# A change to a kernel

A Trainium2 kernel in raw Bass. Each change is traced through the code before it is run; then its result is given, and at the end why.

## The inputs

From the reference program:

~~~python
kernel_name = 'mk_decoder_preln_d1_seqx_r8_f1b4e3'
~~~

The reference program's inputs, by name, type and shape:

~~~text
x: float32 [32, 128, 128]
ctx_1024: float32 [32, 128, 128]
L0_attn_Wq: float32 [128, 128]
L0_attn_bq: float32 [128]
L0_attn_Wk: float32 [128, 128]
L0_attn_bk: float32 [128]
L0_attn_Wv: float32 [128, 128]
L0_attn_bv: float32 [128]
L0_attn_Wo: float32 [128, 128]
L0_attn_bo: float32 [128]
L0_xattn_Wq: float32 [128, 128]
L0_xattn_bq: float32 [128]
L0_xattn_Wk: float32 [128, 128]
L0_xattn_bk: float32 [128]
L0_xattn_Wv: float32 [128, 128]
L0_xattn_bv: float32 [128]
L0_ffn_centroids: float32 [8, 128]
L0_ffn_w1: float32 [8, 128, 512]
L0_ffn_b1: float32 [8, 512]
L0_ffn_w2: float32 [8, 512, 128]
L0_ffn_b2: float32 [8, 128]
L0_ffn_gamma: float32 [8, 128]
L0_ffn_beta: float32 [8, 128]
~~~

## The kernel

This version passes the check below. Parts that the changes do not touch are left out, as marked.

~~~python
import numpy as np
import concourse.bass as bass
from concourse import mybir
from contextlib import ExitStack
def preln_decoder_kernel(nc, T, out):
    F32 = mybir.dt.float32
    BF16 = mybir.dt.bfloat16
    I32 = mybir.dt.int32
    U32 = mybir.dt.uint32
    ALU = mybir.AluOpType
    ACT = mybir.ActivationFunctionType
    AX = mybir.AxisListType
    ds = bass.ds
    B, S, D = T["x"].shape
    E, _, F = T["w1"].shape
    H, HD = 16, 8
    G = 4
    NG = B // G
    GS = G * S
# ... lines 20 to 24 left out
    NTILE = B * S // 128 + E - 1
    NTC = NTILE + 1
# ... lines 27 to 29 left out
    SELF_SCALE = 1.0 / float(np.sqrt(D))
    HEAD_SCALE = 1.0 / float(np.sqrt(HD))
# ... lines 32 to 38 left out
    with ExitStack() as stack:
        def sb(name, shape, dt=F32):
            return stack.enter_context(nc.sbuf_tensor(name, shape, dt))
# ... lines 42 to 66 left out
        moments = [sb(f"moments_{i}", [128, G, 2]) for i in range(3)]
        var_eps = [sb(f"var_eps_{i}", [128, G]) for i in range(3)]
        rstd = [sb(f"rstd_{i}", [128, G]) for i in range(3)]
        centred = sb("centred", [128, GS])
# ... lines 71 to 98 left out
        x2 = sb("x2", [128, 2 * GS])
        feats = sb("feats", [128, GS])
        feats_t = sb("feats_t", [128, GS])
        var2 = sb("var2", [128, G])
        rstd2 = sb("rstd2", [128, G])
        pay = sb("pay", [128, G, PAY])
        aff = sb("aff", [128, B, E])
        aff_max = sb("aff_max", [128, G])
        aff_exp = sb("aff_exp", [128, G])
# ... lines 108 to 113 stand in the diff
        all_ones = sb("all_ones", [128, 128], BF16)
        tile_expert = sb("tile_expert", [128, NTC], I32)
        gather_idx = sb("gather_idx", [128, NTC], I32)
        scatter_idx = sb("scatter_idx", [128, NTC], I32)
        room = {"q": [q_stack[:, :].bitcast(F32), 0], "k": [k_stack[:, :].bitcast(F32), 0]}
        def carve(which, n, dt=F32):
            words = n if dt == F32 or dt == I32 else n // 2
            ap, at0 = room[which]
            room[which][1] = at0 + words
            assert at0 + words <= H * GS
            piece = ap[:, at0:at0 + words]
            return piece if dt == F32 else piece.bitcast(dt)
        ffn_row = [carve("q", PAY) for _ in range(RING)]
        ffn_row_t = [carve("k", D) for _ in range(2)]
        ffn_hid = [carve("q", F) for _ in range(2)]
        ffn_relu = [carve("q", F) for _ in range(2)]
        ffn_y = [carve("q", D) for _ in range(2)]
        ffn_out = [x_in[:, (E + n) * D:(E + n + 1) * D] for n in range(RING)]
        beta_cols = self_room[:, 0:E * 128]
# ... lines 133 to 138 stand in the diff
        s2_bank = ps("s2_bank", [128, 1024])
        pv_bank = ps("pv_bank", [128, 1024])
        self_bank = ps("self_bank", [128, 512])
        cross_bank = ps("cross_bank", [128, 512])
        hmax_bank = s1_bank[:, 512:576].bitcast(BF16)
        AFF = 896
        names = """x_loaded ctx_loaded qk_loaded vo_loaded cross_loaded ffn_loaded consts_made sel_made
            ln0_stats ln0_moments ln0_var ln0_rstd ln0_centred xn_ready
            ln1_stats ln1_moments ln1_var ln1_rstd ln1_centred xn2_ready
            ln2_stats ln2_moments ln2_var ln2_rstd ln2_centred feats_ready
            xn_transposed xn_t_ready q_done q_ready k_done k_ready v_done v_ready scores_done scores_ready
            topk_step neg_max_ready self_exp probs_ready inv_ready probs_n_ready probs_transposed probs_t_ready
            attn_done x_bo_ready x1_ready x1_bv_ready
            xn2_transposed xn2_t_ready xq_done xq_ready xq_rest_ready xq_part1 xq_split xq_stored xq_stacked
            ctx_transposed ctx_t_ready xk_done xk_ready xk_rest_ready xk_part1 xk_split xk_stored xk_stacked xv_done xv_ready ones_made
            s1_done s1_max hmax_step hmax_split hmax_transposed hmax_t_ready s2_done s2_exp pv_done
            wsum_inv_ready attended_ready x2_ready
# ... lines 156 to 162 stand in the diff
        s = {n: sem(n) for n in names}
        row_gathered = [sem(f"row_gathered_{r}") for r in range(RING)]
        row_scattered = [sem(f"row_scattered_{r}") for r in range(RING)]
        block = stack.enter_context(nc.Block())
        N_QK = 16 * 4
        N_VO = 16 * 4
        N_CROSS = 16 * 9
        N_FFN = 16 * (2 * E + 2)
        def wait_alone(eng, semaphore, n):
            eng.wait_ge(semaphore, n)
            if not isinstance(n, int):
                eng.nop(nofuse=True)
        def at(t, start, n, p=128):
            return t[0:p, ds(start, n)]
        def grouped(ap):
            return ap.rearrange("p (g n) -> p g n", g=G)
        def spread(ap, shape):
            return ap.to_broadcast(shape)
        def passes(eng, run):
            for g in range(-3, 2):
                run(g)
            with eng.Fori(2, NG - 4) as g:
                run(g)
            for g in range(NG - 4, NG + 1):
                run(g)
        def stages(g):
            if not isinstance(g, int):
                return True, True, True, True
# ... lines 191 to 196 stand in the diff
        eb = lambda ap: ap.rearrange("p (e b) -> p e b", b=B)
        chosen = carve("k", B * E)
        most = carve("k", B)
        counts = carve("k", 2 * E * B)
        running = carve("k", E * B)
        per_expert = carve("k", E)
        passed = carve("k", E * B)
        tiles_of = carve("k", E)
        tiles_end = carve("k", E)
        shift_of = carve("k", E)
        ones_f = carve("k", E * B)
        slot = carve("k", B)
# ... lines 209 to 215 stand in the diff
        expert_f = carve("k", NTC)
# ... lines 217 to 223 stand in the diff
                step[0] += 1
# ... lines 225 to 231 stand in the diff
            link(dve.tensor_tensor(be(chosen), aff[:, :, :], spread(most.rearrange("p (b a) -> p b a", a=1), [128, B, E]),
                                   ALU.is_equal))
            link(dve.tensor_scalar(per_expert, iota_f[:, 0:E], -1.0, float(E), ALU.mult, ALU.add))
            link(dve.tensor_tensor(be(chosen), be(chosen), spread(per_expert.rearrange("p (a e) -> p a e", a=1), [128, B, E]),
                                   ALU.mult))
            link(dve.tensor_reduce(most, be(chosen), AX.X, ALU.max))
            link(dve.tensor_tensor(onehot.rearrange("p (e b) -> p b e", b=B), be(chosen),
                                   spread(most.rearrange("p (b a) -> p b a", a=1), [128, B, E]), ALU.is_equal))
            dve.memset(ones_f, 1.0).then_inc(s["onehot_ready"], 1)
            dve.wait_ge(s["counts_done"], 1)
            link(dve.tensor_copy(counts, s1_bank[:, 0:2 * E * B]))
            total = counts[:, E * B:2 * E * B]
            dve.wait_ge(s["onehot_ready"], 1)
            link(dve.tensor_tensor_scan(running, ones_f, total, 0.0, ALU.mult, ALU.add))
            link(dve.tensor_reduce(per_expert, eb(total), AX.X, ALU.add))
            link(dve.tensor_scalar(chosen[:, 0:B], iota_f[:, 0:B], 128.0, None, ALU.mult))
            link(dve.tensor_tensor(eb(passed), spread(per_expert.rearrange("p (e a) -> p e a", a=1), [128, E, B]),
                                   spread(chosen[:, 0:B].rearrange("p (a b) -> p a b", a=1), [128, E, B]), ALU.is_gt))
            link(dve.tensor_reduce(tiles_of, eb(passed), AX.X, ALU.add))
            link(dve.tensor_tensor_scan(tiles_end, ones_f[:, 0:E], tiles_of, 0.0, ALU.mult, ALU.add))
            link(dve.tensor_tensor(shift_of, tiles_end, tiles_of, ALU.subtract))
            link(dve.scalar_tensor_tensor(shift_of, shift_of, 128.0, per_expert, ALU.mult, ALU.add))
            link(dve.tensor_tensor(shift_of, shift_of, eb(running)[:, :, B - 1], ALU.subtract))
            link(dve.tensor_tensor(running, running, total, ALU.subtract))
            link(dve.tensor_tensor(running, running, counts[:, 0:E * B], ALU.add))
            link(dve.tensor_tensor(eb(running), eb(running), spread(shift_of.rearrange("p (e a) -> p e a", a=1), [128, E, B]),
                                   ALU.add))
# ... lines 259 to 296 stand in the diff
                step(t // RING, t % RING)
            with eng.Fori(1, NTILE // RING) as i:
                for r in range(RING):
                    step(i, r)
            for t in range(NTILE // RING * RING, last):
                step(t // RING, t % RING)
        def tile(i, r, ahead):
            t = RING * i + r + ahead
            return t, (r + ahead) % RING, not isinstance(i, int) or 0 <= t < NTILE
        def expert_of(eng, t):
            col = tile_expert[0:1, t:t + 1] if isinstance(t, int) else tile_expert[0:1, ds(t, 1)]
# ... lines 308 to 320 stand in the diff
            pe.wait_ge(s["experts_ready"], 1)
            pe.wait_ge(s["b1_ready"], E)
            pe.wait_ge(s["w1_scaled"], E)
            def step(i, r):
                t, k, there = tile(i, r, 1)
                if there:
# ... lines 327 to 330 left out
                    pe.transpose(cross_bank[:, 0:128], ffn_row[k][:, 0:D], ident[:, :]).then_inc(s["row_transposed"], 1)
# ... lines 332 to 342 left out
                if there:
# ... lines 344 to 348 left out
                    for c in range(FC):
                        m = pe.matmul(bank[:, 0:D], ffn_relu[k % 2][:, c * 128:(c + 1) * 128],
                                      at(w2, e * (FC * D) + c * D, D), start=c == 0, stop=c == FC - 1)
                    m.then_inc(s["y_done"], 1)
            tiles(pe, step, -1, NTILE + 1)
        def ffn_vector(dve):
            def step(i, r):
                t, k, there = tile(i, r, 1)
                if there:
# ... lines 358 to 362 left out
                    dve.tensor_tensor(by_chunk(ffn_hid[k % 2]), by_chunk(s1_bank[:, (k % 2) * F:(k % 2 + 1) * F]),
                                      spread(at(b1_cols, e * FC, FC).rearrange("p (c a) -> p c a", a=1), [128, FC, 128]),
                                      ALU.add).then_inc(s["hid_ready"], 1)
                t, k, there = tile(i, r, 0)
                if there:
# ... lines 368 to 370 left out
                    dve.tensor_tensor(ffn_y[k % 2], bank[:, 0:D], at(b2_rows, e * D, D), ALU.add).then_inc(s["y_biased"], 1)
# ... lines 372 to 375 left out
                    dve.scalar_tensor_tensor(ffn_out[k], ffn_y[k % 2], ffn_row[k][:, 2 * D:2 * D + 1], ffn_row[k][:, D:2 * D],
                                             ALU.mult, ALU.add).then_inc(s["result_ready"], 1)
            tiles(dve, step, -1, NTILE)
        def ffn_scalar(act):
            def step(i, r):
                t, k, there = tile(i, r, 1)
                if there:
# ... lines 383 to 385 left out
                    act.activation(ffn_row_t[k % 2], cross_bank[:, 0:128], ACT.Copy).then_inc(s["row_t_ready"], 1)
                t, k, there = tile(i, r, 2)
                if there:
                    e = expert_of(act, t)
                    if not isinstance(i, int) or t >= 2:
                        act.wait_ge(s["hid_done"], t - 1)
                    act.activation(ffn_w1[k % 2], at(w1, e * F, F), ACT.Copy).then_inc(s["w1_picked"], 1)
                t, k, there = tile(i, r, 0)
                if there:
                    act.wait_ge(s["hid_ready"], t + 1)
# ... lines 396 to 410 stand in the diff
                    pool.indirect_dma_start(out=ffn_row[k], out_offset=None, in_=rows,
                                            in_offset=bass.IndirectOffsetOnAxis(ap=gather_idx[:, t:t + 1].bitcast(U32), axis=0))\
                        .then_inc(row_gathered[k], 16)
                if old >= 0:
                    pool.indirect_dma_start(out=out_rows,
                                            out_offset=bass.IndirectOffsetOnAxis(ap=scatter_idx[:, old:old + 1].bitcast(U32), axis=0),
# ... lines 417 to 422 left out
        def _(sp):
            def load_x(g):
                sp.dma_start(grouped(at(x_in, (g % 4) * GS, GS)),
# ... lines 426 to 440 left out
            def store(g, name, parts, scratch, reads):
                for a in range(NPART):
# ... lines 443 to 446 left out
                    sp.dma_start(scratch[:, a, :, :], parts[:, a, :]).then_inc(s[name + "_stored"], 16)
            def stack_parts(g, name, scratch, stacked, pieces):
# ... lines 449 to 453 left out
                for row, a, n in pieces:
                    src = scratch[:, a:a + n, :, :].rearrange("h c d t -> (c d) h t")
                    dst = stacked[row * HD:(row + n) * HD, ds(half(g) * H * GS, H * GS)]
                    sp.dma_start(dst.rearrange("p (h t) -> p h t", h=H), src).then_inc(s[name + "_stacked"], 16)
            def load_biases():
                wait_alone(sp, s["attn_done"], NG)
                wait_alone(sp, s["x_bo_ready"], NG)
                sp.dma_start(b1_cols[:, :], T["b1_t"]).then_inc(s["ffn_loaded"], 16)
                sp.dma_start(b2_rows, T["b2"].rearrange("e d -> (e d)").partition_broadcast(128)).then_inc(s["ffn_loaded"], 16)
            def run(g):
                has_f, has_c, has_e, has_s = stages(g)
                if isinstance(g, int) and g + 5 < NG:
# ... lines 466 to 469 left out
                if not isinstance(g, int) or 0 <= g + 1 < NG:
                    stack_parts(g + 1, "xk", k_scratch, k_stack, K_PIECES)
                    stack_parts(g + 1, "xq", q_scratch, q_stack, Q_PIECES)
                if not isinstance(g, int) or 0 < g + 3 < NG:
# ... lines 474 to 478 left out
                if isinstance(g, int) and g == NG - 3:
                    load_biases()
                if has_f:
                    wait_alone(sp, s["pay_ready"], g)
# ... lines 483 to 487 left out
            def load_ffn():
                for e in range(E):
                    sp.dma_start(at(w1, e * F, F), T["w1"][e, :, :]).then_inc(s["ffn_loaded"], 16)
                    sp.dma_start(at(w2, e * FC * D, FC * D).rearrange("p (c d) -> p c d", c=FC),
                                 T["w2"][e, :, :].rearrange("(c p) d -> p c d", c=FC)).then_inc(s["ffn_loaded"], 16)
            for g in range(-3, NG - 5):
# ... lines 494 to 496 left out
            with sp.Fori(NG - 5, NG - 3) as g:
                run(g)
            for g in range(NG - 3, NG):
                run(g)
            run(NG)
        def norm_stats(dve, n, src, base, g, ready, count):
# ... lines 503 to 505 left out
            for b in range(G):
                dve.bn_stats(stats[n][:, b, :], at(src, base + b * S, S)).then_inc(s[f"ln{n}_stats"], 1)
        def norm_moments(dve, n, g):
            for b in range(G):
                wait_alone(dve, s[f"ln{n}_stats"], G * g + b + 1)
                dve.bn_aggr(moments[n][:, b, :], stats[n][:, b, :]).then_inc(s[f"ln{n}_moments"], 1)
            dve.wait_ge(s[f"ln{n}_moments"], G * g + G)
            dve.tensor_scalar(var_eps[n][:, :], moments[n][:, :, 1], EPS, None, ALU.add).then_inc(s[f"ln{n}_var"], 1)
        def norm_rstd(pool, n, g):
            wait_alone(pool, s[f"ln{n}_var"], g + 1)
            pool.tensor_tensor(rstd[n][:, :], var_eps[n][:, :], minus_half[:, :], ALU.pow).then_inc(s[f"ln{n}_rstd"], 1)
        def norm_apply(pool, n, g, src, centred_buf, dst, done):
            shape = [128, G, S]
            pool.tensor_tensor(grouped(centred_buf), grouped(src), spread(moments[n][:, :, 0:1], shape),
                               ALU.subtract).then_inc(s[f"ln{n}_centred"], 1)
            wait_alone(pool, s[f"ln{n}_centred"], g + 1)
            wait_alone(pool, s[f"ln{n}_rstd"], g + 1)
            pool.tensor_tensor(grouped(dst), grouped(centred_buf),
                               spread(rstd[n][:, :].rearrange("p (g a) -> p g a", a=1), shape),
                               ALU.mult).then_inc(s[done], 1)
        @block.gpsimd
        def _(pool):
# ... lines 528 to 534 left out
            def later_constants():
                pool.memset(head_sel[:, :, :], 0.0).then_inc(s["consts_made"], 1)
                pool.memset(xv[:, :], 1.0).then_inc(s["ones_made"], 1)
                pool.memset(hmax_parts[:, :], 0.0).then_inc(s["ones_made"], 1)
                pool.memset(earlier[:, :], 1.0).then_inc(s["consts_made"], 1)
                pool.memset(all_ones[:, :], 1.0).then_inc(s["consts_made"], 1)
                pool.iota(iota_i[:, :], pattern=[[1, 128]], base=0, channel_multiplier=0).then_inc(s["consts_made"], 1)
                pool.iota(place_i[:, :], pattern=[[0, 1]], base=1, channel_multiplier=1).then_inc(s["consts_made"], 1)
                wait_alone(pool, s["consts_made"], 10)
# ... lines 544 to 549 stand in the diff
                    if i > 0:
                        wait_alone(pool, s["sel_made"], i)
                    pool.affine_select(out=head_sel[:, :, :], in_=head_sel[:, :, :], compare_op=ALU.not_equal, fill=1.0,
                                       base=-H * i, pattern=[[-1, H], [0, 128]], channel_multiplier=1)\
                        .then_inc(s["sel_made"], 1)
            def split_rest(g, name, full, rest, parts):
                wait_alone(pool, s[name + "_ready"], 2 * g + 2)
                if name == "xq":
                    wait_alone(pool, s["xk_split"], g + 1)
                elif later(g, 1):
                    wait_alone(pool, s["xq_split"], g)
                pool.tensor_tensor(rest[:, :], full[:, :], parts[:, 0, :], ALU.subtract).then_inc(s[name + "_rest_ready"], 1)
            def split_last(g, name, rest, parts):
                wait_alone(pool, s[name + "_part1"], g + 1)
                pool.tensor_tensor(parts[:, 2, :], rest[:, :], parts[:, 1, :], ALU.subtract).then_inc(s[name + "_split"], 1)
            def add_attended(g, j):
                n = G * g + j
                wait_alone(pool, s["attended_ready"], n + 1)
                pool.tensor_tensor(at(x2, half(g) * GS + j * S, S), at(x1_bv, (g % 4) * GS + j * S, S),
                                   attended[:, (j % 2) * S:(j % 2 + 1) * S], ALU.add).then_inc(s["x2_ready"], 1)
            def first_norm(h):
# ... lines 571 to 575 left out
                norm_apply(pool, 0, h, at(x_in, (h % 4) * GS, GS), centred[:, :], xn[:, :], "xn_ready")
            def scale_w1(e):
                wait_alone(pool, s["b1_done"], e + 1)
                pool.tensor_scalar(w1[:, e * F:(e + 1) * F], w1[:, e * F:(e + 1) * F], gamma_t[:, e:e + 1], 1.0,
                                   ALU.mult, ALU.mult).then_inc(s["w1_scaled"], 1)
            def run(g):
                has_f, has_c, has_e, has_s = stages(g)
                f, e, h = g - 1, g + 2, g + 3
                if isinstance(g, int) and g == NG - 1:
# ... lines 585 to 589 left out
                if has_f:
                    add_attended(f, 3)
                if not isinstance(g, int) or 0 <= e - 1 < NG:
                    split_last(e - 1, "xq", rest, xq_parts)
                if has_e:
                    if later(e, 1):
                        wait_alone(pool, s["x1_ready"], e)
                    pool.tensor_tensor(grouped(x_bo[:, :]), grouped(at(x_in, (e % 4) * GS, GS)),
                                       spread(bo_rows[:, :].rearrange("p (a n) -> p a n", a=1), [128, G, S]),
                                       ALU.add).then_inc(s["x_bo_ready"], 1)
                    split_rest(e, "xk", xk, rest, xk_parts)
                if has_c:
                    if later(g, 2):
                        wait_alone(pool, s["pay_ready"], g - 1)
                    add_attended(g, 0)
                if has_e:
                    split_last(e, "xk", rest, xk_parts)
                if has_f:
# ... lines 608 to 620 stand in the diff
                if has_f:
                    pool.tensor_tensor(var2[:, :], rstd[2][:, :], rstd[2][:, :], ALU.mult).then_inc(s["rstd2_step"], 1)
                    wait_alone(pool, s["rstd2_step"], 3 * f + 1)
                    pool.tensor_tensor(rstd2[:, :], var2[:, :], moments[2][:, :, 1], ALU.mult).then_inc(s["rstd2_step"], 1)
                    wait_alone(pool, s["rstd2_step"], 3 * f + 2)
                    pool.tensor_scalar(var2[:, :], rstd2[:, :], 1.0, EPS, ALU.mult, ALU.add).then_inc(s["rstd2_step"], 1)
                    wait_alone(pool, s["rstd2_step"], 3 * f + 3)
# ... lines 628 to 634 stand in the diff
                    add_attended(g, 2)
                if isinstance(g, int) and g == NG - 1:
                    for expert in range(E // 2, E):
                        scale_w1(expert)
                if has_e:
                    pool.tensor_tensor(grouped(at(x1_bv, (e % 4) * GS, GS)), grouped(x1[:, :]),
                                       spread(xbv_rows[:, :].rearrange("p (a n) -> p a n", a=1), [128, G, S]),
                                       ALU.add).then_inc(s["x1_bv_ready"], 1)
                if has_f:
                    wait_alone(pool, s["rstd2_ready"], f + 1)
                    pool.tensor_tensor(pay[:, :, 0:D], grouped(feats[:, :]),
                                       spread(rstd2[:, :].rearrange("p (g a) -> p g a", a=1), [128, G, S]),
                                       ALU.mult).then_inc(s["pay_ready"], 1)
                if not isinstance(g, int) or h + 1 < NG:
# ... lines 649 to 660 left out
        def _(dve):
# ... lines 662 to 665 left out
            def topk(g, r):
                for b in range(G):
# ... lines 668 to 670 left out
                    elif r > 0:
                        wait_alone(dve, s["topk_step"], 32 * g + 8 * (r - 1) + 4 + b + 1)
                    dve.max(best8[:, b, r, :], at(src, b * S, S)).then_inc(s["topk_step"], 1)
                for b in range(G):
                    src = scores if r == 0 else left
                    wait_alone(dve, s["topk_step"], 32 * g + 8 * r + b + 1)
                    dve.match_replace(at(left, b * S, S), best8[:, b, r, :], at(src, b * S, S), TAKEN)\
# ... lines 678 to 684 left out
            def hmax_split(g, j):
# ... lines 686 to 689 left out
                parts = [hmax_parts[:, i * 128 + a * H:i * 128 + (a + 1) * H] for a in range(2)]
                maxima = neg_hmax[:, i * H:(i + 1) * H]
                dve.tensor_copy(parts[0], maxima).then_inc(s["hmax_step"], 1)
                dve.wait_ge(s["hmax_step"], n + 1)
                dve.tensor_tensor(parts[1], maxima, parts[0], ALU.subtract).then_inc(s["hmax_split"], 1)
            def normalise(g, j):
# ... lines 696 to 702 left out
                dve.tensor_tensor(attended[:, i * S:(i + 1) * S].rearrange("p (h d) -> p h d", d=HD), pv[:, :, 0:HD],
                                  spread(wsum_inv[:, :].rearrange("p (h a) -> p h a", a=1), [128, H, HD]),
                                  ALU.mult).then_inc(s["attended_ready"], 1)
            def next_maxima(g, j, u):
                g2, j2 = (g, j + 1) if j + 1 < G else (g + 1, 0)
                if isinstance(g2, int) and not 0 <= g2 < NG:
# ... lines 709 to 713 left out
            def expert_bias(g, n):
                if isinstance(g, int) and NG - 2 <= g < NG:
                    expert = (g - (NG - 2)) * (E // 2) + n
# ... lines 717 to 720 left out
                    dve.tensor_tensor(place, self_bank[:, 0:F].rearrange("p (c n) -> p c n", c=FC)[:, :, 0], place, ALU.add).then_inc(s["b1_ready"], 1)
            def run(g):
                has_f, has_c, has_e, has_s = stages(g)
                f, e, h = g - 1, g + 2, g + 3
                if isinstance(g, int) and g == NG - 2:
                    dve.wait_ge(s["attn_done"], NG)
                    dve.tensor_copy(beta_cols.rearrange("p (e n) -> p e n", e=E),
                                    spread(beta_t[:, :].rearrange("p (e a) -> p e a", a=1), [128, E, 128]))\
                       .then_inc(s["beta_made"], 1)
                if not isinstance(g, int) or h + 1 < NG:
                    first_norm(h + 1)
                if isinstance(g, int) and g == -3:
                    dve.wait_ge(s["vo_loaded"], N_VO)
                    dve.tensor_copy(bv_cols[:, :], spread(bv_col[:, 0:1], [128, 128])).then_inc(s["bv_made"], 1)
                    dve.wait_ge(s["wvo_done"], 1)
                    dve.tensor_copy(wvo_t[:, :], cross_bank[:, 0:D]).then_inc(s["wvo_ready"], 1)
                    dve.tensor_copy(bvo_rows[:, :], cross_bank[:, D:2 * D]).then_inc(s["wvo_ready"], 1)
# ... lines 738 to 740 left out
                if has_f:
                    normalise(f, 3)
                if has_e:
# ... lines 744 to 746 left out
                    dve.tensor_scalar(neg_max[:, :], best8[:, :, 0, 0], -SELF_SCALE, None, ALU.mult)\
# ... lines 748 to 752 left out
                if has_e:
# ... lines 754 to 756 left out
                    for b in range(G):
                        dve.wait_ge(s["self_exp"], G * e + b + 1)
                        dve.scalar_tensor_tensor(at(probs, b * S, S), at(left, b * S, S), TAKEN, at(expd, b * S, S),
                                                 ALU.is_equal, ALU.mult, accum_out=prob_sum[:, b:b + 1])\
# ... lines 761 to 766 left out
                    for b in range(G):
                        dve.tensor_scalar(at(probs_n, b * S, S), at(probs, b * S, S), prob_inv[:, b:b + 1], 0.0,
                                          ALU.mult, ALU.max).then_inc(s["probs_n_ready"], 1)
                expert_bias(g, 0)
                if has_c:
                    normalise(g, 0)
                    next_maxima(g, 1, 0)
                if has_f:
                    norm_stats(dve, 2, x2, half(f) * GS, f, "x2_ready", G * g)
# ... lines 776 to 781 stand in the diff
                    dve.wait_ge(s["attn_done"], e + 1)
                    dve.wait_ge(s["x_bo_ready"], e + 1)
                    if later(e, 1):
                        dve.wait_ge(s["x1_bv_ready"], e)
                    dve.tensor_tensor(x1[:, :], cross_bank[:, :], x_bo[:, :], ALU.add).then_inc(s["x1_ready"], 1)
                    norm_stats(dve, 1, x1, 0, e, "x1_ready", e + 1)
# ... lines 788 to 796 left out
                if has_s:
# ... lines 798 to 801 left out
                    dve.tensor_tensor(grouped(at(v, half(h) * GS, GS)), grouped(self_bank[:, :]),
                                      spread(bvo_rows[:, :].rearrange("p (a n) -> p a n", a=1), [128, G, S]),
                                      ALU.add).then_inc(s["v_ready"], 1)
                if has_f:
# ... lines 806 to 816 left out
                if has_f:
# ... lines 818 to 827 left out
                if has_f:
                    dve.wait_ge(s["aff_exp_ready"], g)
                    dve.tensor_scalar(aff_den[:, :], aff_exp[:, :], 1.0, None, ALU.add).then_inc(s["aff_den_ready"], 1)
                expert_bias(g, 3)
                if has_f:
# ... lines 833 to 839 left out
        def _(act):
# ... lines 841 to 847 left out
            def evacuate(dst, bank, done, count, ready, bias=None):
                act.wait_ge(s[done], count)
                if bias is None:
                    act.activation(dst, bank, ACT.Copy).then_inc(s[ready], 1)
                else:
                    act.activation(dst, bank, ACT.Identity, bias=bias_cols[:, bias:bias + 1]).then_inc(s[ready], 1)
            def exps(g, j, u):
# ... lines 855 to 858 left out
                act.activation(weights[:, u, :], s2_bank[:, (u % 2) * GS:(u % 2 + 1) * GS], ACT.Exp,
                               scale=HEAD_SCALE).then_inc(s["s2_exp"], 1)
# ... lines 861 to 865 left out
            def part0(g, name, parts, bias):
                act.activation(parts[:, 0, :], cross_bank[:, :], ACT.Identity, bias=bias_cols[:, bias:bias + 1])\
                   .then_inc(s[name + "_ready"], 1)
            def part1(g, name, rest, parts):
                act.wait_ge(s[name + "_rest_ready"], g + 1)
                act.activation(parts[:, 1, :], rest[:, :], ACT.Copy).then_inc(s[name + "_part1"], 1)
            def run(g):
                has_f, has_c, has_e, has_s = stages(g)
                e, h = g + 2, g + 3
                def step(n, before, after):
# ... lines 876 to 879 left out
                    after()
                    g2, j2 = (g, n // 2 + 1) if n // 2 + 1 < G else (g + 1, 0)
                    if n % 2 == 1 and has_c and not (isinstance(g2, int) and not 0 <= g2 < NG):
                        hmax_out(g2, j2)
                def context():
# ... lines 885 to 887 left out
                    if has_e:
                        evacuate(ctx_t[:, :], cross_bank[:, :], "ctx_transposed", e + 1, "ctx_t_ready")
                def keys_and_weights():
                    if not isinstance(g, int) or 0 <= e - 1 < NG:
                        part1(e - 1, "xq", rest, xq_parts)
                    if has_e:
# ... lines 894 to 896 left out
                        evacuate(xk[:, :], cross_bank[:, :], "xk_done", e + 1, "xk_ready", 3)
# ... lines 898 to 901 left out
                        for b in range(G):
                            act.activation(at(expd, b * S, S), at(scores, b * S, S), ACT.Exp, bias=neg_max[:, b:b + 1],
                                           scale=SELF_SCALE).then_inc(s["self_exp"], 1)
                def values():
                    if has_e:
# ... lines 907 to 909 left out
                        act.activation(at(xv, (e % 4) * G * H * HC, G * H * HC)
                                       .rearrange("p (n c) -> p n c", c=HC)[:, :, 0:HD],
                                       cross_bank[:, :].rearrange("p (n c) -> p n c", c=HD), ACT.Copy)\
# ... lines 913 to 919 left out
                def probs_out():
                    if has_e:
                        evacuate(probs_t[:, :], cross_bank[:, :], "probs_transposed", e + 1, "probs_t_ready")
# ... lines 923 to 931 left out
                def feats_out():
                    if has_f:
                        evacuate(feats_t[:, :], cross_bank[:, :], "feats_transposed", g, "feats_t_ready")
                def xn2_out():
                    if has_e:
                        evacuate(xn2_t[:, :], cross_bank[:, :], "xn2_transposed", e + 1, "xn2_t_ready")
                def cross_queries():
                    if has_e:
# ... lines 940 to 942 left out
                        evacuate(xq[:, :], cross_bank[:, :], "xq_done", e + 1, "xq_ready", 2)
                        part0(e, "xq", xq_parts, 2)
                def affinity_exp():
                    if has_f:
# ... lines 947 to 949 left out
                        act.activation(aff_exp[:, :], aff_max[:, :], ACT.Exp, scale=-1.0).then_inc(s["aff_exp_ready"], 1)
# ... lines 951 to 965 left out
        def _(pe):
            def transposed(src, bank, g, ready, count, done):
                pe.wait_ge(s[ready], count)
                for b in range(G):
                    m = pe.transpose(bank[:, b * S:(b + 1) * S], src(b), ident[:, :])
                m.then_inc(s[done], 1)
# ... lines 972 to 974 left out
            def stack_at(g, j, h):
                return half(g) * H * GS + h * GS + j * S
            def s1(g, j, u):
# ... lines 978 to 985 left out
                for i in range(4):
                    o = stack_at(g, j, 4 * u + i)
                    m = pe.matmul(s1_bank[:, (u % 2) * GS + i * S:(u % 2) * GS + (i + 1) * S], at(q_stack, o, S),
                                  at(k_stack, o, S), start=True, stop=True)
                m.then_inc(s["s1_done"], 1)
            def s2(g, j, u):
# ... lines 992 to 996 left out
                for i in range(4):
                    o = stack_at(g, j, 4 * u + i)
                    to = s2_bank[:, (u % 2) * GS + i * S:(u % 2) * GS + (i + 1) * S]
                    pe.matmul(to, at(k_stack, o, S), at(q_stack, o, S), start=True, stop=False)
# ... lines 1001 to 1008 left out
            def pv(g, j, u):
# ... lines 1010 to 1017 left out
                for i in range(4):
                    h = u * 4 + i
                    m = pe.matmul(pv_bank[:, (j % 2) * 512 + h * HC:(j % 2) * 512 + (h + 1) * HC],
                                  weights[:, u, i * S:(i + 1) * S],
                                  at(xv, (g % 4) * G * H * HC + (j * H + h) * HC, HC), start=True, stop=True)
                m.then_inc(s["pv_done"], 1)
            def run(g):
                has_f, has_c, has_e, has_s = stages(g)
                e, h, f = g + 2, g + 3, g - 1
                def step(n, before, after):
# ... lines 1028 to 1030 left out
                    ahead = not isinstance(g2, int) or 0 <= g2 < NG
                    if has_c and u == 0:
                        s2(g, j, u)
                        s2(g, j, u + 1)
                    if ahead and has_c:
                        for w in (u, u + 1):
                            s1(g2, j2, w)
# ... lines 1038 to 1046 stand in the diff
                        pv(g, j, u + 1)
                def context():
                    if isinstance(g, int) and g == -2:
                        pe.wait_ge(s["cross_loaded"], N_CROSS)
                        pe.wait_ge(s["wvo_ready"], 2)
                    if has_e:
                        pe.wait_ge(s["ctx_loaded"], 16 * (e + 1))
                        if later(e, 1):
                            pe.wait_ge(s["xq_ready"], 2 * e)
                        transposed(lambda b: ctx_in[:, b * S:(b + 1) * S], cross_bank, e, "consts_made", 10,
                                   "ctx_transposed")
                def cross_keys():
                    if has_e:
                        project(cross_bank, xwk_t, ctx_t, "ctx_t_ready", e + 1, "xk_done")
                def cross_values():
                    if has_e:
                        pe.wait_ge(s["xk_ready"], 2 * e + 2)
                        for b in range(G):
                            m = pe.matmul(cross_bank[:, b * D:(b + 1) * D], ctx_t[:, b * S:(b + 1) * S], xwv_t[:, :],
# ... lines 1066 to 1075 left out
                def probs_rows():
                    if has_e:
                        pe.wait_ge(s["xv_ready"], e + 1)
                        transposed(lambda b: probs_n[:, b * S:(b + 1) * S], cross_bank, e, "probs_n_ready", G * e + G,
                                   "probs_transposed")
                def attention():
                    if has_e:
                        pe.wait_ge(s["probs_t_ready"], e + 1)
                        pe.wait_ge(s["v_ready"], e + 1)
                        for b in range(G):
                            m = pe.matmul(cross_bank[:, b * D:(b + 1) * D], probs_t[:, b * S:(b + 1) * S],
                                          at(v, half(e) * GS + b * D, D), start=True, stop=True)
# ... lines 1088 to 1096 left out
                            m = pe.matmul(self_bank[:, b * S:(b + 1) * S], q_t[:, b * S:(b + 1) * S],
                                          k_t[:, b * S:(b + 1) * S], start=True, stop=True)
                        m.then_inc(s["scores_done"], 1)
                def feats_rows():
                    if has_f:
                        if has_e:
# ... lines 1103 to 1109 stand in the diff
                        pe.wait_ge(s["scores_ready"], h + 1)
                        if isinstance(h, int) and h == 0:
                            pe.wait_ge(s["wvo_ready"], 2)
                        for b in range(G):
                            m = pe.matmul(self_bank[:, b * D:(b + 1) * D], xn_t[:, b * S:(b + 1) * S], wvo_t[:, :],
                                          start=True, stop=True)
                        m.then_inc(s["v_done"], 1)
                def affinities():
                    if has_f:
# ... lines 1119 to 1125 left out
                def xn2_rows():
                    if has_e:
                        pe.wait_ge(s["x1_ready"], e + 1)
                        if has_f:
                            pe.wait_ge(s["feats_t_ready"], f + 1)
                        transposed(lambda b: xn2[:, b * S:(b + 1) * S], cross_bank, e, "xn2_ready", e + 1,
                                   "xn2_transposed")
                def cross_queries():
                    if has_e:
                        project(cross_bank, xwq_t, xn2_t, "xn2_t_ready", e + 1, "xq_done")
                def expert_bias(n):
                    if isinstance(g, int) and NG - 2 <= g < NG:
                        expert = (g - (NG - 2)) * (E // 2) + n
# ... lines 1139 to 1152 left out
                if isinstance(g, int) and g == -3:
                    pe.wait_ge(s["vo_loaded"], N_VO)
                    pe.matmul(cross_bank[:, 0:D], wv[:, :], wo_t[:, :], start=True, stop=True)
                    pe.wait_ge(s["bv_made"], 1)
                    pe.matmul(cross_bank[:, D:2 * D], bv_cols[:, :], wo_t[:, :], start=True, stop=True)\
# ... lines 1158 to 1201 left out
~~~

## The check

Each version is built for the chip and then run in the instruction-level simulator with its race detector on. The run must end, and the outputs must be finite and agree with the reference within bounds. A version can fail by a data race, a semaphore race, a deadlock, NaN or inf, wrong values, a read of memory that it has not written, or a refusal by the build. The simulator fills memory that was never written with NaN and refuses most reads of bytes that still belong to an earlier tile.

## Change 1, to the kernel above

~~~diff
--- before.py
+++ after.py
@@ -108,6 +108,7 @@
         aff_den = sb("aff_den", [128, G])
         iota_i = sb("iota_i", [128, 128], I32)
         iota_f = sb("iota_f", [128, 128])
+        iota_bf = sb("iota_bf", [128, 128], BF16)
         place_i = sb("place_i", [128, 1], I32)
         place_f = sb("place_f", [128, 1])
         earlier = sb("earlier", [128, 128], BF16)
@@ -133,6 +134,7 @@
         ffn_w1 = [self_room[:, E * 128 + n * F:E * 128 + (n + 1) * F] for n in range(2)]
         b2_rows = x_in[:, 0:E * D]
         lo_hot = carve("k", B * 128, BF16)
+        apart = self_room[:, 8 * GS:8 * GS + 8 * 128]
         hi_hot = carve("k", B * 2 * NTC, BF16)
         onehot = carve("k", E * B, BF16)
         s1_bank = ps("s1_bank", [128, 1024])
@@ -156,7 +158,7 @@
             feats_transposed feats_t_ready aff_done aff_ready aff_max_ready aff_exp_ready aff_den_ready alpha_ready
             rstd2_step rstd2_ready base_ready pay_ready pay_stored bv_made xk_zeroed xq_zeroed wvo_done wvo_ready
             beta_made b1_done b1_ready w1_scaled iota_made
-            route_step onehot_ready counts_done slots_ready tok_done tok_ready experts_ready
+            route_step onehot_ready counts_done slots_ready lo_ready apart_ready lo_hot_made tok_done tok_ready experts_ready
             row_transposed row_t_ready hid_done hid_ready w1_picked relu_ready
             y_done y_biased result_ready
             """.split()
@@ -191,6 +193,10 @@
             return 0 <= g - 1, 0 <= g < NG, 0 <= g + 2 < NG, g + 3 < NG
         def half(g):
             return g % 2
+        def last_group(g):
+            return isinstance(g, int) and g == NG - 1
+        def feats_count(f):
+            return f + G if last_group(f) else f + 1
         def later(g, first):
             return not isinstance(g, int) or g >= first
         be = lambda ap: ap.rearrange("p (b e) -> p b e", e=E)
@@ -209,7 +215,8 @@
         slot_i = carve("k", B, I32)
         hi_i = carve("k", B, I32)
         lo_i = carve("k", B, I32)
-        hi_f = carve("k", B)
+        hi_bf = carve("k", B, BF16)
+        neg_lo = carve("k", B)
         lo_f = carve("k", B)
         hi_eq = carve("k", B * NTC, BF16)
         after = carve("k", NTC * E)
@@ -217,7 +224,10 @@
         token_f = carve("k", NTC)
         empty_f = carve("k", NTC)
         index_f = carve("k", NTC)
-        LO_CHUNK = 8
+        ACT_CHUNK = 8
+        DVE_LO = B - ACT_CHUNK
+        col = lambda ap: ap.rearrange("p (b a) -> p b a", a=1)
+        row = lambda ap: ap.rearrange("p (a n) -> p a n", a=1)
         def route_vector(dve):
             step = [0]
             def link(ins):
@@ -225,7 +235,7 @@
                 ins.then_inc(s["route_step"], 1)
                 dve.wait_ge(s["route_step"], step[0])
             dve.wait_ge(s["aff_ready"], NG)
-            dve.wait_ge(s["iota_made"], 4)
+            dve.wait_ge(s["iota_made"], 5)
             dve.wait_ge(s["attended_ready"], B)
             dve.wait_ge(s["s2_done"], 4 * B)
             link(dve.tensor_reduce(most, aff[:, :, :], AX.X, ALU.max))
@@ -259,38 +269,34 @@
             link(dve.tensor_tensor(running, running, onehot, ALU.mult))
             link(dve.tensor_reduce(slot, running.rearrange("p (e b) -> p b e", b=B), AX.X, ALU.add))
             link(dve.tensor_copy(slot_i, slot))
+            link(dve.tensor_scalar(lo_i, slot_i, 127, None, ALU.bitwise_and))
+            dve.tensor_scalar(neg_lo, lo_i, -1.0, None, ALU.mult).then_inc(s["lo_ready"], 1)
+            dve.tensor_copy(lo_f, lo_i).then_inc(s["lo_ready"], 1)
             link(dve.tensor_scalar(hi_i, slot_i, 7, None, ALU.logical_shift_right))
-            link(dve.tensor_scalar(lo_i, slot_i, 127, None, ALU.bitwise_and))
-            link(dve.tensor_copy(hi_f, hi_i))
-            link(dve.tensor_copy(lo_f, lo_i))
-            col = lambda ap: ap.rearrange("p (b a) -> p b a", a=1)
-            row = lambda ap: ap.rearrange("p (a n) -> p a n", a=1)
-            link(dve.tensor_tensor(hi_eq.rearrange("p (b n) -> p b n", b=B), spread(row(iota_f[:, 0:NTC]), [128, B, NTC]),
-                                   spread(col(hi_f), [128, B, NTC]), ALU.is_equal))
+            link(dve.tensor_copy(hi_bf, hi_i))
+            link(dve.tensor_tensor(hi_eq.rearrange("p (b n) -> p b n", b=B), spread(row(iota_bf[:, 0:NTC]), [128, B, NTC]),
+                                   spread(col(hi_bf), [128, B, NTC]), ALU.is_equal))
             parts = hi_hot.rearrange("p (b k n) -> p b k n", b=B, k=2)
             heq = hi_eq.rearrange("p (b n) -> p b n", b=B)
             dve.tensor_scalar(parts[:, :, 0, :], heq, place_f[:, 0:1], None, ALU.mult).then_inc(s["slots_ready"], 1)
-            dve.tensor_tensor(parts[:, :, 1, :], heq, spread(col(iota_f[:, 0:B]), [128, B, NTC]), ALU.mult)\
+            dve.tensor_tensor(parts[:, :, 1, :], heq, spread(col(iota_bf[:, 0:B]), [128, B, NTC]), ALU.mult)\
                .then_inc(s["slots_ready"], 1)
-            for b in range(0, B, LO_CHUNK):
-                dve.tensor_tensor(lo_hot[:, b * 128:(b + LO_CHUNK) * 128].rearrange("p (b n) -> p b n", b=LO_CHUNK),
-                                  spread(row(iota_f[:, :]), [128, LO_CHUNK, 128]),
-                                  spread(col(lo_f[:, b:b + LO_CHUNK]), [128, LO_CHUNK, 128]),
+            dve.wait_ge(s["lo_ready"], 2)
+            for b in range(DVE_LO):
+                dve.tensor_scalar(lo_hot[:, b * 128:(b + 1) * 128], iota_bf[:, :], lo_f[:, b:b + 1], None,
                                   ALU.is_equal).then_inc(s["slots_ready"], 1)
+            dve.wait_ge(s["tok_done"], 1)
+            link(dve.tensor_copy(token_f, self_bank[:, 0:NTC]))
+            link(dve.tensor_scalar(index_f, self_bank[:, NTC:2 * NTC], float(S), -1.0, ALU.mult, ALU.add))
+            link(dve.tensor_tensor(index_f, token_f, index_f, ALU.add))
+            dve.tensor_scalar(gather_idx[:, :], index_f, 0.0, None, ALU.max).then_inc(s["tok_ready"], 1)
+            link(dve.tensor_scalar(empty_f, token_f, 0.5, float(2 * B * S), ALU.is_lt, ALU.mult))
+            dve.tensor_tensor(scatter_idx[:, :], empty_f, index_f, ALU.add).then_inc(s["tok_ready"], 1)
             link(dve.tensor_tensor(after.rearrange("p (t e) -> p t e", e=E), spread(col(iota_f[:, 0:NTC]), [128, NTC, E]),
                                    spread(row(tiles_end), [128, NTC, E]), ALU.is_ge))
             link(dve.tensor_reduce(expert_f, after.rearrange("p (t e) -> p t e", e=E), AX.X, ALU.add))
             link(dve.tensor_scalar(expert_f, expert_f, float(E - 1), None, ALU.min))
             dve.tensor_copy(tile_expert[:, :], expert_f).then_inc(s["experts_ready"], 1)
-            dve.wait_ge(s["tok_done"], 1)
-            link(dve.tensor_copy(token_f, self_bank[:, 0:NTC]))
-            link(dve.tensor_scalar(empty_f, token_f, 0.5, float(2 * B * S), ALU.is_lt, ALU.mult))
-            link(dve.tensor_scalar(index_f, self_bank[:, NTC:2 * NTC], float(S), -1.0, ALU.mult, ALU.add))
-            link(dve.tensor_tensor(token_f, token_f, index_f, ALU.add))
-            link(dve.tensor_scalar(index_f, token_f, 0.0, None, ALU.max))
-            dve.tensor_copy(gather_idx[:, :], index_f).then_inc(s["tok_ready"], 1)
-            link(dve.tensor_tensor(empty_f, empty_f, token_f, ALU.add))
-            dve.tensor_copy(scatter_idx[:, :], empty_f).then_inc(s["tok_ready"], 1)
             ffn_vector(dve)
         def tiles(eng, step, first, last):
             for t in range(first, RING):
@@ -308,13 +314,15 @@
             return eng.value_load(col, min_val=0, max_val=E - 1)
         def ffn_tensor(pe):
             pe.wait_ge(s["onehot_ready"], 1)
-            pe.wait_ge(s["iota_made"], 4)
+            pe.wait_ge(s["iota_made"], 5)
             pe.matmul(s1_bank[:, 0:E * B], earlier[:, :], onehot, start=True, stop=True)
             pe.matmul(s1_bank[:, E * B:2 * E * B], all_ones[:, :], onehot, start=True, stop=True)\
               .then_inc(s["counts_done"], 1)
             for b in range(B):
-                if b % LO_CHUNK == 0:
-                    pe.wait_ge(s["slots_ready"], 3 + b // LO_CHUNK)
+                if b < DVE_LO:
+                    pe.wait_ge(s["slots_ready"], 3 + b)
+                elif (b - DVE_LO) % ACT_CHUNK == 0:
+                    pe.wait_ge(s["lo_hot_made"], 1 + (b - DVE_LO) // ACT_CHUNK)
                 m = pe.matmul(self_bank[:, 0:2 * NTC], lo_hot[:, b * 128:(b + 1) * 128],
                               hi_hot[:, b * 2 * NTC:(b + 1) * 2 * NTC], start=b == 0, stop=b == B - 1)
             m.then_inc(s["tok_done"], 1)
@@ -396,15 +404,25 @@
                     if not isinstance(i, int) or t >= 2:
                         act.wait_ge(s["y_done"], t - 1)
                     act.activation(ffn_relu[k % 2], ffn_hid[k % 2], ACT.Relu).then_inc(s["relu_ready"], 1)
+            act.wait_ge(s["lo_ready"], 1)
+            for b in range(DVE_LO, B):
+                act.activation(apart[:, (b % 8) * 128:(b % 8 + 1) * 128], iota_f[:, :], ACT.Square,
+                               bias=neg_lo[:, b:b + 1]).then_inc(s["apart_ready"], 1)
+                if (b + 1) % ACT_CHUNK == 0:
+                    act.wait_ge(s["apart_ready"], b + 1 - DVE_LO)
+                    act.activation(lo_hot[:, (b + 1 - ACT_CHUNK) * 128:(b + 1) * 128], apart[:, 0:ACT_CHUNK * 128], ACT.Relu,
+                                   bias=1.0, scale=-1.0).then_inc(s["lo_hot_made"], 1)
             act.wait_ge(s["experts_ready"], 1)
             act.wait_ge(s["w1_scaled"], E)
             tiles(act, step, -2, NTILE)
         def ffn_pool(pool):
             wait_alone(pool, s["s2_done"], 4 * B)
-            wait_alone(pool, s["tok_ready"], 2)
             wait_alone(pool, s["pay_stored"], 16 * NG)
+            wait_alone(pool, s["tok_ready"], 1)
             for t in range(NTILE + RING):
                 k, old = t % RING, t - RING
+                if old == 0:
+                    wait_alone(pool, s["tok_ready"], 2)
                 if old >= 0:
                     pool.wait_ge(s["result_ready"], old + 1)
                 if t < NTILE:
@@ -544,6 +562,7 @@
                 pool.affine_select(out=earlier[:, :], in_=earlier[:, :], compare_op=ALU.is_gt, fill=0.0, base=0,
                                    pattern=[[1, 128]], channel_multiplier=-1).then_inc(s["iota_made"], 1)
                 pool.tensor_copy(iota_f[:, :], iota_i[:, :]).then_inc(s["iota_made"], 1)
+                pool.tensor_copy(iota_bf[:, :], iota_i[:, :]).then_inc(s["iota_made"], 1)
                 pool.tensor_copy(place_f[:, :], place_i[:, :]).then_inc(s["iota_made"], 1)
                 pool.memset(pay[:, :, 2 * D:PAY], 0.0).then_inc(s["iota_made"], 1)
                 for i in range(2):
@@ -608,13 +627,14 @@
                     norm_rstd(pool, 2, f)
                     if later(f, 1):
                         wait_alone(pool, s["feats_transposed"], f)
-                    norm_apply(pool, 2, f, at(x2, half(f) * GS, GS), centred[:, :], feats[:, :], "feats_ready")
+                    if not last_group(f):
+                        norm_apply(pool, 2, f, at(x2, half(f) * GS, GS), centred[:, :], feats[:, :], "feats_ready")
                 if has_e:
                     norm_rstd(pool, 1, e)
                     if later(e, 1):
                         wait_alone(pool, s["xn2_transposed"], e)
                     if has_f:
-                        wait_alone(pool, s["feats_ready"], f + 1)
+                        wait_alone(pool, s["feats_ready"], feats_count(f))
                     norm_apply(pool, 1, e, x1[:, :], centred[:, :], xn2[:, :], "xn2_ready")
                 if has_c:
                     add_attended(g, 1)
@@ -628,7 +648,7 @@
                     pool.tensor_tensor(rstd2[:, :], var2[:, :], minus_half[:, :], ALU.pow).then_inc(s["rstd2_ready"], 1)
                     if later(f, 1):
                         wait_alone(pool, s["pay_stored"], 16 * f)
-                    wait_alone(pool, s["feats_ready"], f + 1)
+                    wait_alone(pool, s["feats_ready"], feats_count(f))
                     pool.tensor_tensor(pay[:, :, D:2 * D], grouped(at(x2, half(f) * GS, GS)), grouped(feats[:, :]),
                                        ALU.add).then_inc(s["base_ready"], 1)
                 if has_c:
@@ -776,6 +796,14 @@
                     if later(f, 1):
                         dve.wait_ge(s["rstd2_ready"], f)
                     norm_moments(dve, 2, f)
+                if has_f and last_group(f):
+                    dve.wait_ge(s["feats_transposed"], f)
+                    dve.wait_ge(s["base_ready"], f)
+                    dve.wait_ge(s["pay_ready"], f)
+                    dve.wait_ge(s["ln2_rstd"], f + 1)
+                    for b in range(G):
+                        dve.tensor_scalar(at(feats, b * S, S), at(x2, half(f) * GS + b * S, S), moments[2][:, b, 0:1],
+                                          rstd[2][:, b:b + 1], ALU.subtract, ALU.mult).then_inc(s["feats_ready"], 1)
                 if has_c:
                     next_maxima(g, 1, 2)
                 if has_e:
@@ -1038,9 +1066,9 @@
                     if has_c and u == 2:
                         s2(g, j, u)
                         s2(g, j, u + 1)
+                    after()
                     if has_c:
                         pv(g, j, u)
-                    after()
                     if ahead and u == 2 and has_c:
                         hmax_rows(g2, j2)
                     if has_c:
@@ -1103,7 +1131,7 @@
                             pe.wait_ge(s["x1_ready"], e + 1)
                         if isinstance(g, int) and g == NG - 1:
                             pe.wait_ge(s["xq_ready"], 2 * NG)
-                        transposed(lambda b: feats[:, b * S:(b + 1) * S], cross_bank, f, "feats_ready", f + 1,
+                        transposed(lambda b: feats[:, b * S:(b + 1) * S], cross_bank, f, "feats_ready", feats_count(f),
                                    "feats_transposed")
                 def self_values():
                     if has_s:
~~~

### Trace

1. The hunks, in order.
 - `iota_bf`, new bf16 tensor, 256 bytes per partition.
 - `apart`, an alias of `self_room` columns 8*GS to 8*GS+1024.
 - Semaphores `lo_ready`, `apart_ready`, `lo_hot_made`.
 - `last_group` and `feats_count`.
 - Carves `hi_bf` and `neg_lo` replace `hi_f`; `ACT_CHUNK`, `DVE_LO`, `col` and `row`.
 - `iota_made` count 5 in DVE and PE.
 - Slot split: `lo_hot` shared between DVE and ACT; index arithmetic moved before `tile_expert`.
 - PE token matmuls wait on two semaphores.
 - ACT builds the last part of `lo_hot`.
 - Pool waits `tok_ready` 1, then 2 at `old == 0`.
 - Pool writes `iota_bf`.
 - Last `feats` group moves from Pool to DVE; three waits use `feats_count`.
 - PE `after()` moves ahead of `pv(g, j, u)`.

2. Sizes. `grouped` buffers and the bank widths give S = D = 128, G = 4, GS = 512. `expert_bias` n of 0 to 3 gives E = 8. The "k" room holds 8192 words; B = 64 would need 4096 for `lo_hot` plus 64*72 = 4608 for `hi_hot`, too many, so B = 32 fits, NG = 8, NTILE = 39, NTC = 40, DVE_LO = 24. The carve change is 16+32 words for the former 32; known large pieces are 2048+1280+640, far below 8192. The text leaves no space question there.

3. `iota_made`. Increments: `affine_select`, `iota_f`, `iota_bf`, `place_f`, `pay` memset: five. Both printed waits ask for 5. `iota_bf` reads `iota_i` after `wait_alone(pool, s["consts_made"], 10)`. Values 0 to 127 are exact in bf16. Closed.

4. DVE slot chain. `lo_i` is linked, so it has completed before `neg_lo` and `lo_f` read it. `neg_lo` raises `lo_ready` to 1, `lo_f` to 2. `hi_bf` (0 to 38, exact) is linked before `hi_eq`. DVE waits `lo_ready` 2 before `lo_f` is used as a pointer scalar. The Trainium skill's Vector page says a same-engine read after write needs a semaphore, and here each has one. Two fp32 pointer scalars never mix with another dtype. The two `parts` writes give `slots_ready` 1 and 2, then b = 0 gives 3, b = 23 gives 26.

5. Does ACT's half give the same one-hot? b = 24 writes `apart[:, 0:128]`, b = 31 columns 896:1024. `Square` gives (iota - lo)^2, an integer at most 16129. At b = 31, (b+1) % 8 == 0: wait `apart_ready` ≥ 8, eight increments issued. `Relu` of 1 - x gives 1 at x = 0 and 0 elsewhere, into `lo_hot[:, 3072:4096]`. There is a single chunk, so `apart` is never rewritten. `bias=1.0` is a constant bias, which the engine takes as an immediate or pointer. ACT reads `iota_f` from Pool: DVE waited 5 before `lo_ready`, so ACT inherits the order. The `lo_hot` bytes alias `k_stack`, last read by `s2`/`s1`; DVE's `s2_done` ≥ 128 precedes `lo_ready`. Closed.

6. Is `apart` free? `beta_cols` takes 0:1024, `ffn_w1` 1024:2048, `apart` 4096:5120: disjoint. The earlier tenants are self-attention buffers in left-out lines; self-attention finished before DVE's `attended_ready` ≥ B and `s2_done` ≥ 4B. The size and tenant list of `self_room` are left out; nothing printed contradicts the alias.

7. PE. b = 0 waits `slots_ready` 3, covering both halves of `hi_hot`; b = 23 waits 26; b = 24 waits `lo_hot_made` 1. One accumulation group in `self_bank`, started at b = 0, unbroken. `expert_bias` reads of `self_bank` on DVE precede `slots_ready` 3. No cycle: DVE waits `tok_done` after its own 24 writes, and ACT waits only on `lo_ready` and itself.

8. Index arithmetic. Token present: b*128 - 1 + place. Empty: -1, gather max gives 0, scatter 8192 - 1 = 8191, as before. The removed final copies were dtype conversions, now done on output. `index_f` is linked before both readers; `empty_f` is linked before the add. `gather_idx` is complete at `tok_ready` 1, `scatter_idx` at 2. Pool's first scatter is at old = 0, right after the wait for 2. Early gathers write `ffn_row` in "q", freed by `s2_done`, while DVE's remaining `after` work is in "k". `tile_expert` still has `experts_ready`.

9. Last `feats`, g = 8, f = 7. Pool has raised `feats_ready` to 7; DVE adds 4, total 11 = 7 + G. Could a DVE increment meet an earlier wait for 7? The f = 6 waiters are PE's transposes and two Pool waits at g = 7. DVE first waits `feats_transposed` ≥ 7 and `base_ready` ≥ 7, `pay_ready` ≥ 7; those follow all three waits. No semaphore race. The same waits cover the three old readers of `feats`.

10. Inputs of that computation: `moments[2]` passed DVE's wait `ln2_moments` ≥ 32; `rstd[2]` has `ln2_rstd` ≥ 8; `x2` was awaited up to 32 by `norm_stats`. Formula (x - mean)*rstd matches `norm_apply`. Cycle test: DVE raises `ln2_var` 8, Pool makes `rstd`, DVE makes `feats`, Pool waits 11 only later. At g = 8 has_e is false, so `centred` has no waiting user and `ln2_centred` stopping at 7 strands nobody. A register f gives `f + 1` as before.

11. PE reorder. Can `after()` wait for something that needs `pv(g, j, u)`? `normalise` reads all sixteen heads, so it needs the u+1 product, which stood after `after()` already. Another consumer is the reuse of `weights[:, u]` by `exps` of j+1, two steps later. An evacuation that `after()` of step n awaits would have to sit behind that on ACT; the ACT `step` body and the task table are left out, and no printed line puts it there.

12. Does the reorder drop an ordering that `after()` borrowed from waits inside `pv`? Printed tasks carry their own: `probs_rows` waits `xv_ready`, `attention` `probs_t_ready` and `v_ready`, `self_values` `scores_ready`, `xn2_rows` `x1_ready`. `affinities` is left out along with the bank that `AFF` indexes, so a borrowed wait there can be neither shown nor excluded. Matmuls keep PE program order, and `pv` accumulates nothing across calls.

13. Weighing: no printed line leads to a fault. The riskiest new access is DVE's write of `feats` beside Pool's shared counter, closed by `dve.wait_ge(s["base_ready"], f)` with its two neighbours. Residual doubt lies in the PE reorder and in `self_room`'s hidden layout. The forecast is that the version passes.

Verdict before the run: it passes the check (chance of passing: 77 in 100).

### Result

The version failed with a data race.

~~~text
RaceCondition: Single-core race (core 0)
READ(rstd_2) without proper synchronization with prior op WRITE(rstd_2) which is Pool instruction #225, but this READ is only synchronized with Pool instructions through #224.
Prior Instruction I-955 :  PL TensorTensor wait:S[ln2_var]>=8 out=[dt.float32@rstd_2_set:[[4, 128], [1, 4]]] in=[dt.float32@var_eps_2_set:[[4, 128], [1, 4]], dt.float32@minus_half_set:[[4, 128], [1, 4]]] op=AluOpType.pow  update:S[ln2_rstd]++1
Current Instruction I-957 :  PL TensorTensor wait:S[feats_transposed]>=7 out=[dt.float32@var2_set:[[4, 128], [1, 4]]] in=[dt.float32@rstd_2_set:[[4, 128], [1, 4]], dt.float32@rstd_2_set:[[4, 128], [1, 4]]] op=AluOpType.mult  update:S[rstd2_step]++1
~~~

## Trying a fix

Instruction #225 is Prior I-955, the `ALU.pow` of `norm_rstd(pool, 2, f)` for f = 7, which waits `ln2_var` >= 8. The reader is Current I-957, Pool's `var2` product, which waits `feats_transposed` >= 7 and is ordered only through #224. Pool queue order does not make the write of `rstd_2` visible. Earlier, `norm_apply` waited `ln2_rstd` >= f + 1 between the two; `if not last_group(f):` now skips it, and with it that wait, for group 7. The `feats_ready` wait for 11 stands after the product. Pool must itself wait `ln2_rstd` >= 8; an `else` branch supplies it only where it was lost. The other borrowed inputs are covered: `moments[2]` by `ln2_var`, `x2` through `norm_stats` and `ln2_var`, DVE's read of `rstd[2]` by its own wait.

~~~diff
--- before.py
+++ after.py
@@ -630,4 +630,6 @@
                     if not last_group(f):
                         norm_apply(pool, 2, f, at(x2, half(f) * GS, GS), centred[:, :], feats[:, :], "feats_ready")
+                    else:
+                        wait_alone(pool, s["ln2_rstd"], f + 1)
                 if has_e:
                     norm_rstd(pool, 1, e)
~~~

The eighth `ln2_rstd` increment belongs to the `pow` itself, so the wait for 8 orders the `var2` product after it. It cannot deadlock, since that instruction waits only on `ln2_var`, and no later increment follows. No count or buffer changes. A fault hidden behind this one could still show in the routing code, in the hidden tenants of `self_room` or in the PE reorder, but the printed waits there look complete, so a pass is likely. Chance of passing: 84 in 100.

The patched version failed with a data race.

~~~text
RaceCondition: Single-core race (core 0)
READ(tile_expert) without proper synchronization with prior op WRITE(tile_expert) which is DVE instruction #938, but this READ is only synchronized with DVE instructions through #937.
Prior Instruction I-3224 : DVE TensorCopy wait:S[route_step]>=33 out=[dt.int32@tile_expert_set:[[40, 128], [1, 40]]] in=[dt.float32@k_stack_set+6480:[[8192, 128], [1, 40]]]  update:S[experts_ready]++1
Current Instruction I-3226 : DVE TensorLoad out=[R[DVE_tmp_load_tile_expert_3225]] in=[dt.int32@tile_expert_set:[[40, 1], [1, 1]]] 
~~~

### A second try, on top of the first

The `rstd_2` race is gone, so the first cause and patch hold; a second fault that it hid now shows. Prior I-3224, DVE instruction #938, is the `tensor_copy` into `tile_expert`, and it raises `experts_ready`. Current I-3226 is DVE's own load of `tile_expert`, made by `value_load` in `expert_of`, ordered only through #937. In the kernel before the change, linked index operations followed the copy; their `route_step` waits covered that copy as well. The change moved them ahead, so `ffn_vector(dve)` now follows the copy with no wait. PE and ACT wait `experts_ready` 1 themselves; DVE must do so too. `gather_idx` and `scatter_idx` are read by Pool behind `tok_ready` 1 and 2, so they have no such gap.

~~~diff
--- before.py
+++ after.py
@@ -298,4 +298,5 @@
             link(dve.tensor_scalar(expert_f, expert_f, float(E - 1), None, ALU.min))
             dve.tensor_copy(tile_expert[:, :], expert_f).then_inc(s["experts_ready"], 1)
+            dve.wait_ge(s["experts_ready"], 1)
             ffn_vector(dve)
         def tiles(eng, step, first, last):
~~~

The only `experts_ready` increment comes from the copy itself, which waits on `route_step` alone, so the new wait orders every later DVE load after the write and cannot deadlock. No count or buffer changes. The run has now reached the start of DVE's expert loop, past most of the routing code. What remains is the expert loop, where a left-out line could have borrowed another order; that risk is small beside the evidence for a pass. Chance of passing: 87 in 100.

The patched version passed the check.

The run confirms both waits together; no run tested the second alone, and the patched version was not run on a chip. Each patch cures its race by waiting for the write that is read, and gives up no part of the change. The first try's "the printed waits there look complete" was false: DVE's load of `tile_expert` had none. That `norm_stats` orders `x2` rests on its left-out lines.

## Why change 1 failed

The rule, enforced by the race detector and stated for VectorE by the Trainium skill's Vector page: on Pool and DVE, queue order alone does not order a read after a write on the same engine. The first read was protected by `wait_alone(pool, s[f"ln{n}_rstd"], g + 1)` inside `norm_apply`. DVE's `dve.wait_ge(s["ln2_rstd"], f + 1)` does not protect Pool's `var2` product, which stands before Pool's wait for 11.

The second fault falls under the same rule. `then_inc` only announces the copy into `tile_expert`; the waits of PE and ACT on `experts_ready` do not order DVE's first `value_load` after it, which needs a wait of DVE's own or an explicit drain, or a wait on a later DVE instruction as the later `link` calls gave.

Harm on a chip from the first race is unclear: both Pool instructions cover 128 partitions, so each core reads what it wrote itself. The Trainium skill's GPSIMD page documents stale reads for partitions that a different core wrote in the preceding instruction.

The trace in hindsight. Step 10 failed. It checked DVE's wait on `ln2_rstd` and said "Pool makes `rstd`, DVE makes `feats`, Pool waits 11 only later", but never asked which Pool reads follow the skipped `norm_apply`. It looked at `centred` and `ln2_centred` and passed over the other wait inside that helper. Reading the squaring into `var2` at g = 8 would have shown the missing order.

Step 8 also failed, with "`tile_expert` still has `experts_ready`". PE and ACT wait on it, but the reader on DVE did not, as the run after the first patch showed. Moving the index arithmetic ahead of the copy called for a look at what then stood between the copy and `ffn_vector(dve)`. Step 13's "no printed line leads to a fault" was false for both races.

NG = 8 in step 2 and f = 7 in step 9 agree with the waits for 8 and 7 in the first message; the count 11 is not in it and follows as f + G. Step 9 miscounted the waiters for f = 6, though: at g = 7 `has_e` is false, so the wait before `norm_apply(pool, 1, e, ...)` is not made and one printed Pool wait on `feats_ready` remains, the one before `base_ready`; its conclusion is unaffected. The PE reorder and the alias `apart`, where step 13 left its doubt, stand unchanged in the patched version, which passed.

To carry over. When a helper call is skipped or moved to another engine, or a block of waited instructions is moved ahead of a write, list each wait that leaves and find the later reads and writes that relied on it, on the original engine or ordered through it, including reads of values that engine wrote itself.
